# Shifted-window attention with residual, two normalisations and a box-filter ratio

A Trainium2 kernel in raw Bass, and a series of changes to it. Each change is traced through the code, then its result is given.

The kernel unrolls 32 images into 32 slots each, and every engine walks the same slot numbers, picking its work with `units`, `groups`, `images` and `steps`. The sync queue loads tokens into `tok_in`, restacks split bf16 queries and keys, and stores results. TensorE transposes and projects, forms scores and weighted values and sums squares in PSUM banks such as `bankA`, `bankB` and `bankC`, while ScalarE, VectorE and GpSimd evacuate, normalise, do the softmax and box sums, and form the final ratio. Outside TensorE's own matmuls and transposes, counting semaphores such as `xT_made`, `v_kept` and `ratio_made` order every hand-over, including those between consecutive instructions on one engine.

## The inputs

The reference program's inputs, by name, type and shape:

~~~text
x: float32 [32, 56, 56, 96]
L0_conv_qkv_w: float32 [288, 96]
L0_conv_qkv_b: float32 [288]
L0_conv_proj_w: float32 [96, 96]
L0_conv_proj_b: float32 [96]
L0_conv_rel_table: float32 [169, 12]
~~~

## The kernel

This version passes the check below. Parts that the changes do not touch are left out, as marked.

~~~python
from contextlib import ExitStack
import numpy as np
import concourse.bass as bass
from concourse import mybir
F32 = mybir.dt.float32
BF16 = mybir.dt.bfloat16
ALU = mybir.AluOpType
ACT = mybir.ActivationFunctionType
AX = mybir.AxisListType
IMAGES, SIDE, C = 32, 56, 96
WIN, SHIFT, HEADS = 7, 3, 12
L = WIN * WIN
D = C // HEADS
UNITS = SIDE // WIN
PAIRS = SIDE // WIN // 2
STEPS = UNITS * PAIRS
TOK = UNITS * L
HQ = 4
HG = HEADS // HQ
HP = HEADS // 2
HALF = HEADS // 2 * L
SC = HEADS * L
VC = 2 * (D + 1)
GRP = 3
EPS = 1e-5
TINY = 1e-36
ROWS2 = 2 * SIDE
TILES = 4
PW = SIDE + 4
GROUPS = SIDE // (2 * TILES)
GTOK = TILES * ROWS2
ALL_UNITS = IMAGES * UNITS
ALL_STEPS = IMAGES * STEPS
ALL_GROUPS = IMAGES * GROUPS
LOADS = UNITS
LOAD_AT, FILL_AT, STATS_AT, HIGH_AT, LOW_AT = -82, -54, -53, -27, -27
QK_AT, V_AT, O_AT, TURN_O_AT, PROJ_AT, X1_AT, X1_STATS_AT = -15, 0, 6, 7, 8, 9, 11
STAGE_AT = -10
QK_AHEAD, X_AHEAD = (1 - QK_AT) // 4, (2 - FILL_AT) // 4
Y_AT, PAIR_AT, FOUR_AT, BOX_AT = 53, 54, 55, 56
SQ_AT, DEEP_AT, WIDE_AT, RATIO_AT, OUT_AT, STORE_AT = 57, 58, 59, 60, 61, 62
NORM1 = dict(aggr=-25, mean=-24, dev=-24, var=-23, root=-23, scale=-22, weights=-20, high=-20, fold=-19)
NORM2 = dict(aggr=39, mean=48, dev=48, var=49, root=49, scale=50)
FIRST_SLOT, END_SLOT = LOAD_AT, STEPS * (IMAGES - 1) + 4 * GROUPS + STORE_AT
K_ID, K_ROLL, K_BAND, K_GRP = 0, 128, 240, 336
K_MASK = 432
K_HALF = K_MASK + 4 * L
K_WIDE = K_HALF + 2
QN = 64 + L
K_PICK = K_WIDE + ROWS2
K_N = K_PICK + QN
def shape_constants():
    k = np.zeros((128, K_N), np.float32)
    k[:, K_ID:K_ID + 128] = np.eye(128)
    for j in range(2 * SIDE):
# ... lines 56 to 80 left out
    return k
def units(s, at):
    k = s - at
    return [k // 4] if k % 4 == 0 and 0 <= k // 4 < ALL_UNITS else []
def images(s, at):
    k = s - at
    return [k // STEPS] if k % STEPS == 0 and 0 <= k // STEPS < IMAGES else []
def group_of(k):
    m, v = divmod(k - DEEP_AT // 4, UNITS)
    return GROUPS * m + v if 0 <= m < IMAGES and v < GROUPS else None
def groups(s, at):
    k = s - at
    if k % 4:
        return []
    g = group_of(k // 4 + DEEP_AT // 4)
    return [] if g is None else [g]
def steps(j):
    return [j] if 0 <= j < ALL_STEPS else []
def build(nc, x, wT, bias_row, pT, pb_row, flipped, consts, out):
    ctx = ExitStack()
    with ctx:
        def sb(name, shape, dt=F32):
            return ctx.enter_context(nc.sbuf_tensor(name, shape, dt))
        def psum(name, shape):
            return ctx.enter_context(nc.psum_tensor(name, shape, F32))
        def signal(name):
            return ctx.enter_context(nc.semaphore(name))
        K = sb("K", [128, K_N])
        ident = K[:, K_ID:K_ID + 128]
        roll = K[:, K_ROLL:K_ROLL + 2 * SIDE]
        band = K[0:C, K_BAND:K_BAND + C]
        group = K[0:C, K_GRP:K_GRP + C]
        half_of = K[:, K_HALF:K_HALF + 2]
        pick = K[0:QN, K_PICK:K_PICK + QN]
        wide_count = K[0:ROWS2, K_WIDE:K_WIDE + ROWS2]
        WT = sb("WT", [C + 1, 3 * C])
        DG = sb("DG", [C + 1, C + 1])
        WH = [sb(f"WH{i}", [C + 1, 2 * C], BF16) for i in range(2)]
        WL = [sb(f"WL{i}", [C + 1, 2 * C], BF16) for i in range(2)]
        WHV = [sb(f"WHV{i}", [C + 1, C], BF16) for i in range(2)]
        WLV = [sb(f"WLV{i}", [C + 1, C], BF16) for i in range(2)]
        PT = sb("PT", [C + 1, C])
        table = [sb(f"table{i}", [128, SC]) for i in range(4)]
        tok_in = [sb(f"tok_in{i}", [2 * SIDE, 4, C]) for i in range(LOADS)]
        X = [sb(f"X{i}", [C, UNITS * TOK]) for i in range(2)]
        XH = sb("XH", [C + 1, UNITS * TOK + 16], BF16)
        XL = sb("XL", [C + 1, UNITS * TOK + 16], BF16)
        qn = [[sb(f"qn{p}{i}", [C, 2 * TOK], BF16) for i in range(2)] for p in "hl"]
        kn = [[sb(f"kn{p}{i}", [C, 2 * TOK], BF16) for i in range(2)] for p in "hl"]
        QS = [sb(f"QS{i}", [128, HG, 2 * TOK + 16], BF16) for i in range(2)]
        KS = sb("KS", [128, HG, 2 * TOK], BF16)
        KE = [sb(f"KE{i}", [128, HEADS, 2 * TOK], BF16) for i in range(2)]
        V = [sb(f"V{i}", [128, UNITS, HP, 2, D + 1]) for i in range(2)]
        T = [sb(f"T{i}", [128, HEADS, 64]) for i in range(4)]
        MX = [sb(f"MX{i}", [128, HEADS]) for i in range(4)]
        P32 = [sb(f"P32{i}", [128, HEADS, L]) for i in range(3)]
        bias_raw = P32[0][:, :, :].rearrange("p h k -> p (h k)").rearrange("p (k h) -> p k h", h=HEADS)
        rden = sb("rden", [128, PAIRS * HEADS])
        O = [sb(f"O{i}", [128, PAIRS, C]) for i in range(2)]
        OT = sb("OT", [C + 1, TOK])
        X1 = [sb(f"X1{i}", [C, SIDE * SIDE + 8]) for i in range(2)]
        Y = sb("Y", [C, 2 * TILES, PW])
# ... lines 143 to 146 left out
        SQ = sb("SQ", [C, GTOK])
# ... lines 148 to 203 left out
        PE_LINKS, ACT_LINKS = (3, 2), (14, 11)
# ... lines 205 to 220 left out
        def win_order(ap):
            return ap.rearrange("c (w i j) -> c i w j", w=UNITS, i=WIN)
        def image_rows(first, h2, tiles):
            rows = [(first + h2 + 2 * t + SHIFT) % SIDE for t in range(tiles)]
            cut = [t for t in range(1, tiles) if rows[t] < rows[t - 1]]
            edges = [0] + cut + [tiles]
            return [(a, b - a, rows[a]) for a, b in zip(edges[:-1], edges[1:])]
        def unit_runs(u):
            return [(h2, run) for h2 in range(2) for run in image_rows(WIN * u, h2, 4 - h2)]
        def store_runs(v):
            return [(h2, run) for h2 in range(2) for run in image_rows(2 * TILES * v, h2, TILES)]
        def loads_before(U):
            return 16 * sum(len(unit_runs(u % UNITS)) for u in range(U % LOADS, U + 1, LOADS))
        def stores_before(G):
            return 16 + 16 * sum(len(store_runs(k % GROUPS)) for k in range(G % 2, G, 2))
# ... lines 236 to 238 left out
        def _(sp):
            def load(U):
                m, u = divmod(U, UNITS)
                if U >= LOADS:
                    sp.wait_ge(xT_made, U - LOADS + 1)
                for h2, (t, n, row) in unit_runs(u):
                    src = x[m][row:row + 2 * n - 1:2, :, :].rearrange("t w c -> w t c")
                    sp.dma_start(tok_in[U % LOADS][SIDE * h2:SIDE * h2 + SIDE, t:t + n, :], src
                                 ).then_inc(loaded[U % LOADS], 16)
            def stage(S):
                b = S % 2
                sp.wait_ge(kl_made, 2 * S + 2)
                if S:
                    sp.wait_ge(staged, 16 * (3 * HG + HQ) * S)
                for r, part in enumerate((0, 0, 1)):
                    for gq in range(HG):
                        sp.dma_start(KS[r:128:4, gq, :], kn[part][b][32 * gq:32 * gq + 32, :]
                                     ).then_inc(k_stacked, 16)
                sp.wait_ge(ql_made, 2 * S + 2)
                if S >= 2:
                    sp.wait_ge(scores_made, 2 * PAIRS * (S - 1))
                for r, part in enumerate((0, 1, 0)):
                    for gq in range(HG):
                        sp.dma_start(QS[b][r:128:4, gq, 0:2 * TOK], qn[part][b][32 * gq:32 * gq + 32, :]
                                     ).then_inc(staged, 16)
                sp.wait_ge(k_stacked, 16 * 3 * HG * (S + 1))
                for i in range(HQ):
                    rows = slice(32 * i, 32 * i + 32)
                    sp.dma_start(KE[b][rows, i::HQ, :], KS[rows, :, :]).then_inc(staged, 16)
            def store(G):
                m, v = divmod(G, GROUPS)
                sp.wait_ge(out_made, G + 1)
                for h2, (t, n, row) in store_runs(v):
                    dst = out[m][row:row + 2 * n - 1:2, :, :].rearrange("t w c -> w t c")
                    sp.dma_start(dst, tok_out[G % 2][SIDE * h2:SIDE * h2 + SIDE, t:t + n, :]
                                 ).then_inc(stored[G % 2], 16)
            sp.dma_start(K[:, :], consts).then_inc(consts_in, 16)
            sp.wait_ge(pool_fills, LOADS)
            for U in range(UNITS):
                load(U)
            sp.dma_start(WT[0:C, :], wT).then_inc(consts_in, 16)
            sp.dma_start(WT[C:C + 1, :], bias_row).then_inc(consts_in, 16)
            sp.dma_start(PT[0:C, :], pT).then_inc(consts_in, 16)
            sp.dma_start(PT[C:C + 1, :], pb_row).then_inc(consts_in, 16)
            for i in range(2):
                sp.dma_start(tok_out[i][0:1, 0, :], pb_row).then_inc(stored[i], 16)
            sp.wait_ge(pool_fills, LOADS + 1)
            for q in range(L):
                i, j = q // WIN, q % WIN
                src = flipped[WIN - 1 - i:2 * WIN - 1 - i, WIN - 1 - j:2 * WIN - 1 - j, :]
                sp.dma_start(bias_raw[q:q + 65:64, :, :].rearrange("p (i j) h -> p i (j h)", i=WIN),
                             src.rearrange("(o i) j h -> o i (j h)", o=1).broadcast_to([2, WIN, WIN * HEADS])
                             ).then_inc(bias_in, 16)
            sp.wait_ge(dve_fills, len(scores_operands))
            for s in range(FIRST_SLOT, END_SLOT + 1):
                for U in units(s, LOAD_AT):
                    if U >= UNITS:
                        load(U)
                for U in units(s, STAGE_AT - 4):
                    if U % 2:
                        stage(U // 2)
                for G in groups(s, STORE_AT):
                    store(G)
            for i in range(2):
                sp.wait_ge(stored[i], stores_before(ALL_GROUPS + (ALL_GROUPS - i) % 2))
        @block.tensor
        def _(pe):
            def turn_x(U):
                pe.wait_ge(loaded[U % LOADS], loads_before(U))
                k = U - X_AHEAD
                if k >= 0:
                    pe.wait_ge(v_kept, 2 * (k + 1))
                elif U:
                    pe.wait_ge(x_kept, U)
                for t in range(4):
                    at = 2 * SIDE * t
                    mm = pe.transpose(bankA[0:C, at:at + 2 * SIDE], tok_in[U % LOADS][:, t, :], roll[0:2 * SIDE, :])
                mm.then_inc(xT_made, 1)
            def project(dst, col, m, u, done):
                xs = slice(TOK * u, TOK * u + TOK)
                pe.matmul(dst[0:C, 0:TOK], WH[m % 2][:, col:col + C], XH[:, xs], start=True, stop=False)
                pe.matmul(dst[0:C, 0:TOK], WH[m % 2][:, col:col + C], XL[:, xs], start=False, stop=False)
                pe.matmul(dst[0:C, 0:TOK], WL[m % 2][:, col:col + C], XH[:, xs], start=False, stop=True
                          ).then_inc(done, 1)
            def qk(U):
                m, u = divmod(U, UNITS)
                if u == 0:
                    pe.wait_ge(folded, 2 * m + 1)
                pe.wait_ge(xl_made, U + 1)
                if U >= QK_AHEAD + 2:
                    pe.wait_ge(x1_made, U - QK_AHEAD - 1)
                elif U:
                    pe.wait_ge(ql_made, U)
                project(bankB, 0, m, u, q_made)
                G = group_of(U - QK_AHEAD - 1)
                if G is not None:
                    pe.wait_ge(out_made, G + 1)
                elif U:
                    pe.wait_ge(kl_made, U)
                project(bankC, C, m, u, k_made)
            def values(U):
                m, u = divmod(U, UNITS)
                if u == 0:
                    pe.wait_ge(folded, 2 * m + 2)
                pe.wait_ge(xl_made, min(U + 2, ALL_UNITS) if u < UNITS - 1 else U + 1)
                if U >= 2:
                    pe.wait_ge(o_kept, U - 1)
                else:
                    pe.wait_ge(x_kept, U + X_AHEAD)
                for w in range(2):
                    for p in range(PAIRS):
                        at = TOK * u + L * (2 * p + w)
                        xh, xl = XH[:, at:at + L], XL[:, at:at + L]
                        col = (2 * p + w) * C // 2
                        for part, (lhs, rhs) in enumerate(((xh, WHV), (xh, WLV), (xl, WHV))):
                            for h in range(2):
                                wv = rhs[m % 2][:, :].rearrange("c (a h d) -> c a h d", h=2, d=D)
                                mm = pe.matmul(bankA[64 * h:64 * h + L, col:col + C // 2], lhs, wv[:, :, h, :],
                                               start=(part == 0), stop=(part == 2))
                mm.then_inc(v_made, 1)
            def scores(j):
                U, p = divmod(j, PAIRS)
                u = U % UNITS
                if j % (2 * PAIRS) == 0:
                    pe.wait_ge(staged, 16 * (3 * HG + HQ) * (U // 2 + 1))
                if j:
                    pe.wait_ge(biased, j)
                Q, E = QS[u // 2 % 2], KE[u // 2 % 2]
                for w in range(2):
                    at = TOK * (u % 2) + L * (2 * p + w)
                    for gq, h0, h1 in ((0, 0, 4), (1, 4, 6), (1, 6, 8), (2, 8, 12)):
                        bank, col = divmod(h0 * L, HALF)
                        mm = pe.matmul(pS[64 * w:64 * w + 64, bank, col:col + (h1 - h0) * L],
                                       Q[:, gq, at:at + 64], E[:, h0:h1, at:at + L], start=True, stop=True)
                mm.then_inc(scores_made, 1)
            def turn_scores(j):
                pe.wait_ge(shifted, j + 1)
                if j:
                    pe.wait_ge(p_made, j)
                for h in range(HP):
                    c, at = divmod(h, HP // 2)
                    mm = pe.transpose(pP[:, c, QN * at:QN * at + QN], T[j % 4][0:QN, 2 * h:2 * h + 2, :], pick)
                mm.then_inc(turned, 1)
            def times_v(j):
                U, p = divmod(j, PAIRS)
# ... lines 384 to 388 left out
                for h in range(HP):
                    col = VC * (HP * p + h)
                    for w in range(2):
                        mm = pe.matmul(pO[64 * w:64 * w + L, col:col + VC], P32[j % 3][:, 2 * h + w, :],
                                       V[U % 2][:, 2 * p + w, h, :, :], start=True, stop=True)
                mm.then_inc(pv_made, 1)
            def turn_o(U):
                pe.wait_ge(o_made, U + 1)
# ... lines 397 to 402 left out
                for p in range(PAIRS):
                    mm = pe.transpose(bankA[0:C, QN * p:QN * p + QN], O[U % 2][0:QN, p, :], pick)
                mm.then_inc(oT_made, 1)
            def project_o(U):
                pe.wait_ge(o_kept, U + 1)
                G = group_of(U + 1)
                if G is not None:
                    pe.wait_ge(ratio_made, G + 1)
                elif U + 1 + QK_AHEAD < ALL_UNITS:
                    pe.wait_ge(ql_made, U + 2 + QK_AHEAD)
                pe.matmul(bankB[0:C, 0:TOK], PT[:, :], OT[:, :], start=True, stop=True).then_inc(proj_made, 1)
            def norm_mean(m, which):
                pe.wait_ge(norm_aggr[which], m + 1)
                wait_for_values(m, which, "mean")
                pe.matmul(bankA[0:C, 0:1], group, mv[which][:, 0:1], start=True, stop=True
                          ).then_inc(norm_pe[which], 1)
            def norm_variance(m, which):
                pe.wait_ge(norm_act[which], ACT_LINKS[which] * m + 3)
                pe.matmul(bankA[0:C, 0:1], group, g[which][:, V2:V2 + 1], start=True, stop=True
                          ).then_inc(norm_pe[which], 1)
            def norm_weights(m):
                pe.wait_ge(norm_act[0], ACT_LINKS[0] * m + 12)
                wait_for_values(m, 0, "weights")
                pe.matmul(bankA[0:C + 1, 0:3 * C], DG[:, :], WT[:, :], start=True, stop=True
                          ).then_inc(norm_pe[0], 1)
            def wait_for_values(m, which, link):
                for U in units(STEPS * m + (NORM1, NORM2)[which][link], V_AT):
                    pe.wait_ge(v_kept, 2 * U + 2)
            def wait_for_statistics(s):
                for m in images(s - 1, NORM1["var"]):
                    pe.wait_ge(norm_act[0], ACT_LINKS[0] * m + 5)
                for m in images(s - 1, NORM2["var"]):
                    pe.wait_ge(norm_act[1], ACT_LINKS[1] * m + 5)
                for m in images(s - 2, NORM1["weights"]):
                    pe.wait_ge(folded, 2 * m + 2)
            def deep_squares(G):
                k = STEPS * (G // GROUPS) // 4 + G % GROUPS + DEEP_AT // 4
# ... lines 440 to 446 left out
                for t in range(TILES):
                    mm = pe.matmul(bankB[0:ROWS2, C * t:C * t + C], SQ[:, ROWS2 * t:ROWS2 * t + ROWS2], band,
                                   start=True, stop=True)
                mm.then_inc(csq_made, 1)
            def wide_squares(G):
                pe.wait_ge(csq_kept, G + 1)
                pe.matmul(bankB[0:ROWS2, 0:TILES * C], wide_count, csq[:, :], start=True, stop=True
                          ).then_inc(den_made, 1)
            def deep_y(G):
# ... lines 456 to 461 left out
                for t in range(TILES):
                    mm = pe.matmul(bankC[0:ROWS2, C * t:C * t + C], ybox2[:, ROWS2 * t:ROWS2 * t + ROWS2], band,
                                   start=True, stop=True)
                mm.then_inc(num_made, 1)
            def turn_x1(G):
                m, v = divmod(G, GROUPS)
                pe.wait_ge(numt_made, G + 1)
                for t in range(TILES):
                    at = ROWS2 * (TILES * v + t)
                    mm = pe.transpose(bankC[0:ROWS2, C * t:C * t + C], X1[m % 2][0:C, at:at + ROWS2],
                                      ident[0:C, 0:C])
                mm.then_inc(x1T_made, 1)
            pe.wait_ge(consts_in, 16 * 5)
            pe.wait_ge(dve_fills, len(scores_operands) + 1)
# ... lines 476 to 508 left out
        def _(act):
            act.preload_act_table_set("natural_log_exp_and_others")
            def keep_x(U):
                m, u = divmod(U, UNITS)
                act.wait_ge(xT_made, U + 1)
                if U >= 2 * UNITS:
                    act.wait_ge(x1_made, U - 2 * UNITS + 1)
                src = bankA[0:C, 0:TOK].rearrange("c (i w j) -> c i w j", i=WIN, w=UNITS)
                act.activation(win_order(X[m % 2][:, TOK * u:TOK * u + TOK]), src, ACT.Copy).then_inc(x_kept, 1)
            def high_qk(U):
                b, s = U // 2 % 2, slice(TOK * (U % 2), TOK * (U % 2) + TOK)
                act.wait_ge(q_made, U + 1)
                if U >= 4:
                    act.wait_ge(staged, 16 * (3 * HG + HQ) * (U // 2 - 1))
                act.activation(qn[0][b][:, s], bankB[0:C, 0:TOK], ACT.Copy).then_inc(qh_made, 1)
                act.wait_ge(k_made, U + 1)
                act.activation(kn[0][b][:, s], bankC[0:C, 0:TOK], ACT.Copy).then_inc(kh_made, 1)
            def keep_v(U):
                act.wait_ge(v_made, U + 1)
                if U >= 2:
                    act.wait_ge(pv_made, PAIRS * (U - 1))
                for h in range(2):
                    ps = slice(64 * h, 64 * h + L)
                    act.activation(V[U % 2][ps, :, :, h, 0:D],
                                   bankA[ps, 0:PAIRS * C].rearrange("p (w a d) -> p w a d", w=UNITS, d=D), ACT.Copy
                                   ).then_inc(v_kept, 1)
            def exponentials(j):
                act.wait_ge(turned, j + 1)
                if j >= 3:
                    act.wait_ge(pv_made, j - 2)
                src = pP[:, :, 0:3 * QN].rearrange("p c (a q) -> p c a q", q=QN)[:, :, :, 0:2 * L]
                act.activation(P32[j % 3][:, :, :].rearrange("p (c a w) q -> p c a (w q)", c=2, w=2), src, ACT.Exp
                               ).then_inc(p_made, 1)
            def keep_o(U):
                act.wait_ge(oT_made, U + 1)
                if U:
                    act.wait_ge(proj_made, U)
                src = bankA[0:C, 0:PAIRS * QN].rearrange("c (a q) -> c a q", q=QN)[:, :, 0:2 * L]
                act.activation(OT[0:C, :].rearrange("c (a q) -> c a q", q=2 * L), src, ACT.Copy
                               ).then_inc(o_kept, 1)
            def norm_link(m, which, k, ins):
                ins.then_inc(norm_act[which], 1)
                act.wait_ge(norm_act[which], ACT_LINKS[which] * m + k)
            def norm_deviation(m, which):
                gw = g[which]
                act.wait_ge(norm_pe[which], PE_LINKS[which] * m + 1)
                norm_link(m, which, 1, act.activation(gw[:, MINUS_MEAN:MINUS_MEAN + 1], bankA[0:C, 0:1], ACT.Copy,
                                                      scale=-1.0))
                norm_link(m, which, 2, act.activation(gw[:, DEV:DEV + 1], bankA[0:C, 0:1], ACT.Identity,
                                                      scale=-1.0, bias=mv[which][:, 0:1]))
                norm_link(m, which, 3, act.activation(gw[:, V2:V2 + 1], gw[:, DEV:DEV + 1], ACT.Identity,
                                                      scale=gw[:, DEV:DEV + 1], bias=mv[which][:, 1:2]))
            def norm_root(m, which):
                gw = g[which]
                act.wait_ge(norm_pe[which], PE_LINKS[which] * m + 2)
                norm_link(m, which, 4, act.activation(gw[:, VE:VE + 1], bankA[0:C, 0:1], ACT.Identity,
                                                      bias=epsilon[:, 0:1]))
                norm_link(m, which, 5, act.activation(gw[:, LN:LN + 1], bankA[0:C, 0:1], ACT.Ln,
                                                      bias=epsilon[:, 0:1]))
            def norm_scale(m, which):
                gw = g[which]
                def col(i):
                    return gw[:, i:i + 1]
                norm_link(m, which, 6, act.activation(col(R0), col(LN), ACT.Exp, scale=-0.5))
                norm_link(m, which, 7, act.activation(col(SQR), col(R0), ACT.Square))
                norm_link(m, which, 8, act.activation(col(SQV), col(SQR), ACT.Identity, scale=col(VE)))
                norm_link(m, which, 9, act.activation(col(NW), col(SQV), ACT.Identity, scale=-0.5,
                                                      bias=one_half[:, 0:1]))
                if which and m:
                    act.wait_ge(sq_made, GROUPS * m)
                norm_link(m, which, 10, act.activation(col(RS), col(R0), ACT.Identity, scale=col(NW)))
                if which:
                    norm_link(m, 1, 11, act.activation(col(NB), col(MINUS_MEAN), ACT.Identity, scale=col(RS)))
                else:
                    norm_link(m, 0, 11, act.activation(DG[0:C, C:C + 1], col(MINUS_MEAN), ACT.Identity,
                                                       scale=col(RS)))
                    norm_link(m, 0, 12, act.activation(DG[0:C, 0:C], ident[0:C, 0:C], ACT.Identity, scale=col(RS)))
            def high_weights(m):
                act.wait_ge(norm_pe[0], PE_LINKS[0] * m + 3)
                if m >= 2:
                    act.wait_ge(k_made, UNITS * (m - 1))
                norm_link(m, 0, 13, act.activation(WH[m % 2][:, :], bankA[0:C + 1, 0:2 * C], ACT.Copy))
                if m >= 2:
                    act.wait_ge(v_made, UNITS * (m - 1))
                norm_link(m, 0, 14, act.activation(WHV[m % 2][:, :], bankA[0:C + 1, 2 * C:3 * C], ACT.Copy))
            def normalise(G):
                m, v = divmod(G, GROUPS)
                x1 = X1[m % 2][:, GTOK * v:GTOK * v + GTOK].rearrange("c (r w) -> c r w", w=SIDE)
                if v == 0:
                    act.wait_ge(wrapped, (UNITS + 1) * (m + 1))
                if G:
                    act.wait_ge(ybox_step, 3 * G)
                act.activation(Y[:, :, 2:2 + SIDE], x1, ACT.Identity,
                               bias=g[1][:, NB:NB + 1], scale=g[1][:, RS:RS + 1]).then_inc(y_made, 1)
            def square(G):
                m, v = divmod(G, GROUPS)
                if G:
                    act.wait_ge(csq_made, G)
                act.activation(SQ[:, :], X1[m % 2][:, GTOK * v:GTOK * v + GTOK], ACT.Square,
                               bias=g[1][:, NB:NB + 1], scale=g[1][:, RS:RS + 1]).then_inc(sq_made, 1)
            def square_box(G):
                act.wait_ge(ybox_step, 3 * G + 3)
                if G:
                    act.wait_ge(num_made, G)
                act.activation(ybox2[:, :], ybox[:, :], ACT.Square).then_inc(ybox2_made, 1)
            def keep_squares(G):
                act.wait_ge(csq_made, G + 1)
                if G:
                    act.wait_ge(den_made, G)
                act.activation(csq[:, :], bankB[0:ROWS2, 0:TILES * C], ACT.Copy).then_inc(csq_kept, 1)
            def invert(G):
                act.wait_ge(den_made, G + 1)
                if G:
                    act.wait_ge(numt_made, G)
                act.activation(rd[:, :], bankB[0:ROWS2, 0:TILES * C], ACT.Ln, bias=tiny[0:ROWS2, 0:1]
                               ).then_inc(ln_made, 1)
                act.wait_ge(ln_made, G + 1)
                act.activation(rd[:, :], rd[:, :], ACT.Exp, scale=-1.0).then_inc(rd_made, 1)
            act.wait_ge(ones_ended, 1)
            act.wait_ge(dve_setup, 3)
# ... lines 629 to 659 left out
        def _(dve):
            def add_bias(j):
                U, p = divmod(j, PAIRS)
                dve.wait_ge(scores_made, j + 1)
                if j >= 4:
                    dve.wait_ge(turned, j - 3)
                tab = table[2 * (U % UNITS == UNITS - 1) + (p == PAIRS - 1)]
                dve.tensor_tensor(T[j % 4][:, :, 0:L].rearrange("p (b h) k -> p b h k", b=2),
                                  pS[:, :, 0:HALF].rearrange("p b (h k) -> p b h k", k=L),
                                  tab[:, :].rearrange("p (b h k) -> p b h k", b=2, k=L), ALU.add
                                  ).then_inc(biased, 1)
            def maximum(j):
                dve.wait_ge(biased, j + 1)
                dve.tensor_reduce(MX[j % 4][:, :], T[j % 4][:, :, 0:L],
                                  AX.X, ALU.max).then_inc(maxed, 1)
            def low_q(U):
                b, s = U // 2 % 2, slice(TOK * (U % 2), TOK * (U % 2) + TOK)
                dve.wait_ge(qh_made, U + 1)
                dve.tensor_tensor(qn[1][b][:, s], bankB[0:C, 0:TOK], qn[0][b][:, s], ALU.subtract
                                  ).then_inc(ql_made, 1)
            def low_k(U):
                b, s = U // 2 % 2, slice(TOK * (U % 2), TOK * (U % 2) + TOK)
                dve.wait_ge(kh_made, U + 1)
                dve.tensor_tensor(kn[1][b][:, s], bankC[0:C, 0:TOK], kn[0][b][:, s], ALU.subtract
                                  ).then_inc(kl_made, 1)
            got = pO[:, 0:PAIRS * HP * VC].rearrange("p (a d) -> p a d", d=D + 1)
            def invert_sums(U):
                dve.wait_ge(pv_made, PAIRS * U + PAIRS)
                if U:
                    dve.wait_ge(o_made, U)
                dve.reciprocal(rden[:, :], got[:, :, D]).then_inc(rden_made, 1)
            def divide_o(U):
                dve.wait_ge(rden_made, U + 1)
                if U >= 2:
                    dve.wait_ge(oT_made, U - 1)
                dve.tensor_tensor(O[U % 2][:, :, :].rearrange("p a (h d) -> p (a h) d", d=D), got[:, :, 0:D],
                                  rden[:, :].unsqueeze(2).broadcast_to([128, PAIRS * HEADS, D]), ALU.mult
                                  ).then_inc(o_made, 1)
            def add_residual(U):
                m, u = divmod(U, UNITS)
                dve.wait_ge(proj_made, U + 1)
                if m >= 2:
                    dve.wait_ge(x1T_made, GROUPS * (m - 2) + min(u, GROUPS - 1) + 1)
                dst = X1[m % 2][0:C, TOK * u + SHIFT:TOK * u + SHIFT + TOK].rearrange("c (i w j) -> c i w j", i=WIN, j=WIN)
                src = bankB[0:C, 0:TOK].rearrange("c (w i j) -> c i w j", w=UNITS, i=WIN)
                dve.tensor_tensor(dst, src, win_order(X[m % 2][:, TOK * u:TOK * u + TOK]), ALU.add
                                  ).then_inc(x1_made, 1)
            def stats_of_x1(U):
                m, u = divmod(U, UNITS)
                dve.wait_ge(x1_made, U + 1)
                dve.bn_stats(stats[1][:, u, :], X1[m % 2][0:C, TOK * u + SHIFT:TOK * u + SHIFT + TOK]
                             ).then_inc(x1_stats, 1)
            def stats_of_x(U):
                m, u = divmod(U, UNITS)
                dve.wait_ge(x_kept, U + 1)
                dve.bn_stats(stats[0][:, u, :], X[m % 2][:, TOK * u:TOK * u + TOK]).then_inc(x_stats, 1)
            def norm_mean(m, which):
                dve.wait_ge((x_stats, x1_stats)[which], UNITS * (m + 1))
                if m:
                    dve.wait_ge(norm_act[which], ACT_LINKS[which] * m)
                dve.bn_aggr(mv[which][:, :], stats[which][:, :, :].rearrange("c u s -> c (u s)")
                            ).then_inc(norm_aggr[which], 1)
            def fold(m):
                dve.wait_ge(norm_act[0], ACT_LINKS[0] * m + 14)
                dve.tensor_tensor(WL[m % 2][:, :], bankA[0:C + 1, 0:2 * C], WH[m % 2][:, :], ALU.subtract).then_inc(folded, 1)
                dve.tensor_tensor(WLV[m % 2][:, :], bankA[0:C + 1, 2 * C:3 * C], WHV[m % 2][:, :], ALU.subtract
                                  ).then_inc(folded, 1)
            def scale_squares(G):
                dve.wait_ge(rd_made, G + 1)
                dve.scalar_tensor_tensor(out=bankB[0:ROWS2, 0:TILES * C], in0=bankB[0:ROWS2, 0:TILES * C], scalar=TINY,
                                         in1=rd[:, :], op0=ALU.add, op1=ALU.mult).then_inc(dent_made, 1)
            def scale_boxes(G):
                dve.wait_ge(num_made, G + 1)
                if G:
                    dve.wait_ge(out_made, G)
                dve.scalar_tensor_tensor(out=numt[:, :], in0=bankC[0:ROWS2, 0:TILES * C], scalar=TINY,
                                         in1=rd[:, :], op0=ALU.add, op1=ALU.mult).then_inc(numt_made, 1)
            def ratio(G):
                dve.wait_ge(dent_made, G + 1)
                dve.wait_ge(numt_made, G + 1)
                dve.scalar_tensor_tensor(out=numt[:, :], in0=bankB[0:ROWS2, 0:TILES * C], scalar=-2.0, in1=numt[:, :],
                                         op0=ALU.add, op1=ALU.mult).then_inc(ratio_made, 1)
            def result(G):
                dve.wait_ge(x1T_made, G + 1)
                dve.wait_ge(ratio_made, G + 1)
                dve.wait_ge(stored[G % 2], stores_before(G))
                dve.tensor_tensor(tok_out[G % 2][:, :, :].rearrange("p t c -> p (t c)"),
                                  bankC[0:ROWS2, 0:TILES * C], numt[:, :], ALU.subtract).then_inc(out_made, 1)
            def setup_link(k, ins):
                ins.then_inc(dve_setup, 1)
                dve.wait_ge(dve_setup, k)
            def make_tables():
                dve.wait_ge(bias_in, 16 * L)
                setup_link(8, dve.tensor_copy(table[0][:, :].rearrange("p (h k) -> p h k", h=HEADS),
                                              bias_raw[:, :, :].rearrange("p k h -> p h k")))
                for i, t in enumerate((3, 2, 1, 0)):
                    mask = K[:, K_MASK + L * t:K_MASK + L * t + L].unsqueeze(1).broadcast_to([128, HEADS, L])
                    setup_link(9 + i, dve.tensor_tensor(
                        table[t][:, :].rearrange("p (h k) -> p h k", h=HEADS),
                        table[0][:, :].rearrange("p (h k) -> p h k", h=HEADS), mask, ALU.add))
# ... lines 760 to 768 left out
            for b in range(2):
                setup_link(5 + b, dve.tensor_copy(
                    V[b][:, :, :, :, D].rearrange("p w a h -> p (w a) h"),
                    half_of.unsqueeze(1).broadcast_to([128, UNITS * HP, 2])))
            setup_link(7, dve.tensor_copy(DG[C:C + 1, :], K[C:C + 1, K_ID:K_ID + C + 1]))
            for s in range(FIRST_SLOT, END_SLOT + 1):
                if s == -2:
                    make_tables()
                for m in images(s, NORM1["fold"]):
                    fold(m)
                for j in steps(s + 1):
                    add_bias(j)
                for G in groups(s, RATIO_AT):
                    scale_squares(G)
                    scale_boxes(G)
                    ratio(G)
                for U in units(s, X1_AT):
                    add_residual(U)
                for G in groups(s, OUT_AT):
                    result(G)
                for U in units(s, QK_AT + 1):
                    low_k(U)
                for U in units(s, STATS_AT):
                    stats_of_x(U)
                for j in steps(s + 1):
                    maximum(j)
                for U in units(s, QK_AT):
                    low_q(U)
                for U in units(s, O_AT):
                    invert_sums(U)
                    divide_o(U)
                for U in units(s, X1_AT):
                    if U % UNITS == UNITS - 1:
                        stats_of_x1(U)
                for U in units(s, X1_STATS_AT):
                    if U % UNITS < UNITS - 1:
                        stats_of_x1(U)
                for m in images(s, NORM1["aggr"]):
                    norm_mean(m, 0)
                for m in images(s, NORM2["aggr"]):
                    norm_mean(m, 1)
        @block.gpsimd
        def _(pool):
            def high_x(U):
                m, u = divmod(U, UNITS)
                s = slice(TOK * u, TOK * u + TOK)
                pool.wait_ge(x_kept, U + 1)
                if m:
                    pool.wait_ge(v_made, U - UNITS + 1)
                pool.tensor_copy(XH[0:C, s], X[m % 2][:, s]).then_inc(xh_made, 1)
            def low_x(U):
                m, u = divmod(U, UNITS)
                s = slice(TOK * u, TOK * u + TOK)
                pool.wait_ge(xh_made, U + 1)
                pool.tensor_tensor(XL[0:C, s], X[m % 2][:, s], XH[0:C, s], ALU.subtract).then_inc(xl_made, 1)
            def pairs_of_y(G):
                pool.wait_ge(y_made, G + 1)
                pool.tensor_tensor(y2[:, :, 0:SIDE + 3], Y[:, :, 0:SIDE + 3], Y[:, :, 1:SIDE + 4], ALU.add
                                   ).then_inc(ybox_step, 1)
            def fours_of_y(G):
                pool.wait_ge(ybox_step, 3 * G + 1)
                pool.tensor_tensor(y4[:, :, :], y2[:, :, 0:SIDE], y2[:, :, 2:SIDE + 2], ALU.add
                                   ).then_inc(ybox_step, 1)
            def box(G):
                pool.wait_ge(ybox_step, 3 * G + 2)
                if G:
                    pool.wait_ge(ybox2_made, G)
                pool.tensor_tensor(ybox[:, :].rearrange("c (r w) -> c r w", w=SIDE), y4[:, :, :],
                                   Y[:, :, 4:SIDE + 4], ALU.add).then_inc(ybox_step, 1)
            def wrap(U):
# ... lines 839 to 842 left out
                if U:
                    pool.wait_ge(wrapped, (UNITS + 1) * m + u)
                n = WIN if u < UNITS - 1 else WIN - 1
                pool.tensor_copy(of_row[:, WIN * u:WIN * u + n, 0:SHIFT], after[:, WIN * u:WIN * u + n, 0:SHIFT]
                                 ).then_inc(wrapped, 1)
                if n < WIN:
                    end = SIDE * SIDE
                    pool.wait_ge(wrapped, (UNITS + 1) * m + UNITS)
                    pool.tensor_copy(X1[m % 2][0:C, end - SIDE:end - SIDE + SHIFT], X1[m % 2][0:C, end:end + SHIFT]
                                     ).then_inc(wrapped, 1)
            def shift(j):
                pool.wait_ge(maxed, j + 1)
                t = T[j % 4][:, :, 0:L]
                pool.tensor_tensor(t, t, MX[j % 4][:, :].unsqueeze(2).broadcast_to([128, HEADS, L]),
                                   ALU.subtract).then_inc(shifted, 1)
            zero = [*tok_in, P32[0], XL, V[0], V[1], T[0], T[1], T[2], T[3], O[0], O[1], Y]
            one = [XH, OT]
            for t in zero:
                pool.memset(t[tuple([slice(None)] * len(t.shape))], 0.0).then_inc(pool_fills, 1)
            for t in one:
                pool.memset(t[tuple([slice(None)] * len(t.shape))], 1.0).then_inc(pool_fills, 1)
            pool.wait_ge(pool_fills, len(zero) + len(one))
            pool.memset(XH[0:C, UNITS * TOK:], 0.0).then_inc(ones_ended, 1)
            for s in range(FIRST_SLOT, END_SLOT + 1):
                for G in groups(s, BOX_AT):
                    box(G)
                for j in steps(s + 1):
                    shift(j)
                for G in groups(s, PAIR_AT):
                    pairs_of_y(G)
                for G in groups(s, FOUR_AT):
                    fours_of_y(G)
                for U in units(s, HIGH_AT):
                    high_x(U)
                for U in units(s, LOW_AT):
                    low_x(U)
                for U in units(s, X1_STATS_AT + 1):
# ... lines 880 to 884 left out
def kernel(x, L0_conv_qkv_w, L0_conv_qkv_b, L0_conv_proj_w, L0_conv_proj_b, L0_conv_rel_table):
# ... lines 886 to 898 left out
    args = [nc.dram_tensor(k, a.shape, mybir.dt.from_np(a.dtype), kind="ExternalInput").ap()
            for k, a in arrays.items()]
    out = nc.dram_tensor("out", (IMAGES, SIDE, SIDE, C), F32, kind="ExternalOutput").ap()
# ... lines 902 to 905 left out
~~~

## The check

Each version is built for the chip and then run in the instruction-level simulator with its race detector on. The run must end, and the outputs must be finite and agree with the reference within bounds. A version can fail by a data race (a PSUM bank conflict among them), a semaphore race, a deadlock, NaN or inf, wrong values, a read of memory that it has not written, or a refusal by the build. The simulator fills memory that was never written with NaN and refuses most reads of bytes that still belong to an earlier tile.

## Change 1, to the kernel above

~~~diff
--- before.py
+++ after.py
@@ -792,6 +792,12 @@
                     stats_of_x(U)
                 for j in steps(s + 1):
                     maximum(j)
+                for G in groups(s, RATIO_AT):
+                    scale_squares(G)
+                    scale_boxes(G)
+                    ratio(G)
+                for G in groups(s, OUT_AT):
+                    result(G)
                 for U in units(s, QK_AT):
                     low_q(U)
                 for U in units(s, O_AT):
@@ -855,7 +861,7 @@
                 t = T[j % 4][:, :, 0:L]
                 pool.tensor_tensor(t, t, MX[j % 4][:, :].unsqueeze(2).broadcast_to([128, HEADS, L]),
                                    ALU.subtract).then_inc(shifted, 1)
-            zero = [*tok_in, P32[0], XL, V[0], V[1], T[0], T[1], T[2], T[3], O[0], O[1], Y]
+            zero = [P32[0], XL, V[0], V[1], T[0], T[1], T[2], T[3], O[0], O[1], Y]
             one = [XH, OT]
             for t in zero:
                 pool.memset(t[tuple([slice(None)] * len(t.shape))], 0.0).then_inc(pool_fills, 1)
~~~

The change adds a second set of calls to `scale_squares`, `scale_boxes`, `ratio` and `result` after `maximum`, keeping the first set, and drops `tok_in` from the buffers that the pool fills with zero. Two things are to be checked: whether `numt_made`, `ratio_made` and `out_made` rise once per group, as their waits count, and whether every `tok_in` element that `turn_x` reads has been written.

At slot 60 `groups(s, RATIO_AT)` names group 0, and both sets of calls run in that slot with only `maximum(61)` between them. `numt_made`, `ratio_made` and `out_made` therefore each rise by 2 per group, against waits that count one per group. In the first set `ratio(0)` rewrites `numt` and signals `ratio_made`. In the second, `scale_boxes(0)` writes `numt` after waiting only on `num_made`, because `if G:` skips `out_made`. `maximum(61)` waits on `biased` and the second `scale_squares(0)` on `rd_made`; none of these follows `ratio(0)`. The Trainium skill's VectorE page says the flush between two operations is no data-visibility fence, so the two writes of `numt` are unordered. The second `scale_squares` also multiplies `bankB` by `rd` a second time.

`unit_runs` gives `4 - h2` tiles, so rows 56–111 at `t` = 3 are never loaded. `turn_x` reads `tok_in[U % LOADS][:, t, :]` there, and the fill is gone. Those rows hold NaN, and the second multiplication gives wrong values, but the race on `numt` at slot 60 fails the version by itself.

Verdict: it fails with a data race.

Result: the version failed with a data race.

~~~text
RaceCondition: Single-core race (core 0)
WRITE(numt) without proper synchronization with prior op WRITE(numt) which is DVE instruction #275, but this WRITE is only synchronized with DVE instructions through #274.
Prior Instruction I-73013 : DVE TensorScalarPtr wait:S[numt_made]>=1 out=[dt.float32@numt_set:[[384, 112], [1, 384]]] in=[dt.float32@pM1_set:[[512, 112], [1, 384]], -2, dt.float32@numt_set:[[384, 112], [1, 384]]] op0=AluOpType.add reverse0=False op1=AluOpType.mult reverse1=False apply_transpose=False is_tensor_scalar_addr=False is_scalar_tensor_tensor=True is_tensor_tensor_scan=False negate_second_output=False  update:S[ratio_made]++1
[cut]
~~~

## Change 2, to the kernel above

~~~diff
--- before.py
+++ after.py
@@ -37,10 +37,10 @@
 QK_AT, V_AT, O_AT, TURN_O_AT, PROJ_AT, X1_AT, X1_STATS_AT = -15, 0, 6, 7, 8, 9, 11
 STAGE_AT = -10
 QK_AHEAD, X_AHEAD = (1 - QK_AT) // 4, (2 - FILL_AT) // 4
-Y_AT, PAIR_AT, FOUR_AT, BOX_AT = 53, 54, 55, 56
-SQ_AT, DEEP_AT, WIDE_AT, RATIO_AT, OUT_AT, STORE_AT = 57, 58, 59, 60, 61, 62
+Y_AT, PAIR_AT, FOUR_AT, BOX_AT = 49, 50, 51, 52
+SQ_AT, DEEP_AT, WIDE_AT, RATIO_AT, OUT_AT, STORE_AT = 53, 54, 55, 56, 57, 58
 NORM1 = dict(aggr=-25, mean=-24, dev=-24, var=-23, root=-23, scale=-22, weights=-20, high=-20, fold=-19)
-NORM2 = dict(aggr=39, mean=48, dev=48, var=49, root=49, scale=50)
+NORM2 = dict(aggr=39, mean=44, dev=44, var=45, root=45, scale=46)
 FIRST_SLOT, END_SLOT = LOAD_AT, STEPS * (IMAGES - 1) + 4 * GROUPS + STORE_AT
 K_ID, K_ROLL, K_BAND, K_GRP = 0, 128, 240, 336
 K_MASK = 432
~~~

The change runs the second normalisation from its mean onward, and every group stage from `Y_AT` to `STORE_AT`, four slots earlier. Two things are to be checked: whether `group_of` still names the groups whose `ratio_made` and `out_made` free `bankB` and `bankC`, and whether `bankA` is free of other live values whenever `norm_mean` and `norm_variance` write it for the second normalisation.

`DEEP_AT // 4` goes from 14 to 13, `RATIO_AT` to 56 and `OUT_AT` to 57. `project_o(12)`, with its slot at 8 + 48 = 56, asks `group_of(13)`, which is group 0, whose `ratio` is in slot 56. `qk(18)` also asks `group_of(13)`, and its `QK_AT` slot, 72 - 15 = 57, is group 0's `OUT_AT`. The waits for `bankB` and `bankC` still name the right groups.

For `bankA`, `NORM2["mean"]` puts `norm_mean(0, 1)` in slot 44, and `NORM1["weights"]` puts `norm_weights(2)` in slot 64 - 20 = 44. The first writes `bankA[0:C, 0:1]`; the second writes `bankA[0:C + 1, 0:3 * C]`, which contains that column. `norm_weights(2)` waits for `norm_act[0]` at 40 and `v_kept` at 24. The mean's reader, `norm_deviation(0, 1)`, signals `norm_act[1]`, which `wait_for_statistics` asks for only at slot 46. So with the mean issued, TensorE may write the weights while ScalarE reads the mean: an unordered access to one bank and quadrant, which the skill's PSUM page calls a collision.

Verdict: it fails with a data race.

Result: the version failed with a data race.

~~~text
PsumBankConflict: PSUM bank conflict (core 0): Activation READ(pM0) and the earlier PE WRITE(pM0) both use PSUM bank 5, partitions 0-31, and nothing orders them: the earlier instruction is PE instruction #1962 and engine Activation is only synchronized with PE instructions through #1961. Two engines may not access one 2048-byte PSUM bank within the same 32-partition quadrant at the same time, reads included and whether or not their bytes overlap (here partitions 0-96 on PE and 0-95 on Activation): the bank is one single-ported RAM per partition and the hardware does not arbitrate. On trn2 the NEFF runs to completion and NRT reports TRAINIUM_NC_ERROR_TYPE_PSUM_COLLISION (NRT_EXEC_COMPLETED_WITH_ERR, code 1004), a colliding read can return corrupted data and a colliding Activation or DVE write is mostly dropped; measured for every pairing of a PE write, an Activation read or write and a DVE read or write in one block, clean across quadrants and across banks. Order the two with a semaphore wait, or put them on different banks. (neuron-cc's scheduler fences such pairs, in a pass concourse does not run; Tile serializes the accesses to each PSUM bank.)
[cut]
~~~

## Change 3, to the kernel above

~~~diff
--- before.py
+++ after.py
@@ -348,12 +348,12 @@
                 for w in range(2):
                     for p in range(PAIRS):
                         at = TOK * u + L * (2 * p + w)
-                        xh, xl = XH[:, at:at + L], XL[:, at:at + L]
+                        xh, xl = XH[:, at:at + 64], XL[:, at:at + 64]
                         col = (2 * p + w) * C // 2
                         for part, (lhs, rhs) in enumerate(((xh, WHV), (xh, WLV), (xl, WHV))):
                             for h in range(2):
                                 wv = rhs[m % 2][:, :].rearrange("c (a h d) -> c a h d", h=2, d=D)
-                                mm = pe.matmul(bankA[64 * h:64 * h + L, col:col + C // 2], lhs, wv[:, :, h, :],
+                                mm = pe.matmul(bankA[64 * h:64 * h + 64, col:col + C // 2], lhs, wv[:, :, h, :],
                                                start=(part == 0), stop=(part == 2))
                 mm.then_inc(v_made, 1)
             def scores(j):
~~~

The change widens the stationary slices of `XH` and `XL` in `values` from `L` to 64 columns and the `bankA` outputs from `L` to 64 partitions per half. Two things are to be checked: whether the extra columns, padding included, are written before each matmul and left unchanged during it, and whether the extra `bankA` partitions hold nothing still needed.

A unit's last window starts at `TOK * u` + 343, so 64 columns run 15 past the unit. For `u` below 7 these belong to the next unit, and `values` waits for `xl_made` at `min(U + 2, ALL_UNITS)`, which covers it. For `u` = 7 the slice ends at 3151 of 3152 columns. That padding is set by the fills and by the memset signalling `ones_ended`, on which ScalarE waits before the chain `x_kept`, `xh_made`, `xl_made`. Unit U + 1's columns are next rewritten by `high_x(U + 9)`, which waits for `v_made` at U + 2, after both readers; `low_x` follows `xh_made`.

`keep_v` reads only `slice(64 * h, 64 * h + L)`. The earlier code already wrote columns 0–383 on partitions 0–48 and 64–112. `turn_x`, `turn_o` and the norm links place values from partition 0 and column 0 up to partition 95 or 96, so a live value would already lie under those writes. By the skill's PSUM page a group's first matmul clears the written bits over whole quadrants: 49 rows and 64 rows both cover two.

Verdict: it passes the check.

Result: the version passed the check.

## Change 4, on top of change 3

~~~diff
--- before.py
+++ after.py
@@ -33,14 +33,14 @@
 ALL_STEPS = IMAGES * STEPS
 ALL_GROUPS = IMAGES * GROUPS
 LOADS = UNITS
-LOAD_AT, FILL_AT, STATS_AT, HIGH_AT, LOW_AT = -82, -54, -53, -27, -27
+LOAD_AT, FILL_AT, STATS_AT, HIGH_AT, LOW_AT = -78, -50, -49, -27, -27
 QK_AT, V_AT, O_AT, TURN_O_AT, PROJ_AT, X1_AT, X1_STATS_AT = -15, 0, 6, 7, 8, 9, 11
 STAGE_AT = -10
 QK_AHEAD, X_AHEAD = (1 - QK_AT) // 4, (2 - FILL_AT) // 4
-Y_AT, PAIR_AT, FOUR_AT, BOX_AT = 53, 54, 55, 56
-SQ_AT, DEEP_AT, WIDE_AT, RATIO_AT, OUT_AT, STORE_AT = 57, 58, 59, 60, 61, 62
-NORM1 = dict(aggr=-25, mean=-24, dev=-24, var=-23, root=-23, scale=-22, weights=-20, high=-20, fold=-19)
-NORM2 = dict(aggr=39, mean=48, dev=48, var=49, root=49, scale=50)
+Y_AT, PAIR_AT, FOUR_AT, BOX_AT = 45, 46, 47, 48
+SQ_AT, DEEP_AT, WIDE_AT, RATIO_AT, OUT_AT, STORE_AT = 49, 50, 51, 52, 53, 54
+NORM1 = dict(aggr=-21, mean=-20, dev=-20, var=-19, root=-19, scale=-18, weights=-16, high=-16, fold=-15)
+NORM2 = dict(aggr=39, mean=40, dev=40, var=41, root=41, scale=42)
 FIRST_SLOT, END_SLOT = LOAD_AT, STEPS * (IMAGES - 1) + 4 * GROUPS + STORE_AT
 K_ID, K_ROLL, K_BAND, K_GRP = 0, 128, 240, 336
 K_MASK = 432
@@ -115,8 +115,8 @@
         wide_count = K[0:ROWS2, K_WIDE:K_WIDE + ROWS2]
         WT = sb("WT", [C + 1, 3 * C])
         DG = sb("DG", [C + 1, C + 1])
-        WH = [sb(f"WH{i}", [C + 1, 2 * C], BF16) for i in range(2)]
-        WL = [sb(f"WL{i}", [C + 1, 2 * C], BF16) for i in range(2)]
+        WH = sb("WH", [C + 1, 2 * C], BF16)
+        WL = sb("WL", [C + 1, 2 * C], BF16)
         WHV = [sb(f"WHV{i}", [C + 1, C], BF16) for i in range(2)]
         WLV = [sb(f"WLV{i}", [C + 1, C], BF16) for i in range(2)]
         PT = sb("PT", [C + 1, C])
@@ -311,14 +311,15 @@
                 elif U:
                     pe.wait_ge(x_kept, U)
                 for t in range(4):
-                    at = 2 * SIDE * t
-                    mm = pe.transpose(bankA[0:C, at:at + 2 * SIDE], tok_in[U % LOADS][:, t, :], roll[0:2 * SIDE, :])
+                    n = 2 * SIDE if t < 3 else SIDE
+                    mm = pe.transpose(bankA[0:C, 2 * SIDE * t:2 * SIDE * t + n], tok_in[U % LOADS][0:n, t, :],
+                                      roll[0:n, 0:n])
                 mm.then_inc(xT_made, 1)
-            def project(dst, col, m, u, done):
+            def project(dst, col, u, done):
                 xs = slice(TOK * u, TOK * u + TOK)
-                pe.matmul(dst[0:C, 0:TOK], WH[m % 2][:, col:col + C], XH[:, xs], start=True, stop=False)
-                pe.matmul(dst[0:C, 0:TOK], WH[m % 2][:, col:col + C], XL[:, xs], start=False, stop=False)
-                pe.matmul(dst[0:C, 0:TOK], WL[m % 2][:, col:col + C], XH[:, xs], start=False, stop=True
+                pe.matmul(dst[0:C, 0:TOK], WH[:, col:col + C], XH[:, xs], start=True, stop=False)
+                pe.matmul(dst[0:C, 0:TOK], WH[:, col:col + C], XL[:, xs], start=False, stop=False)
+                pe.matmul(dst[0:C, 0:TOK], WL[:, col:col + C], XH[:, xs], start=False, stop=True
                           ).then_inc(done, 1)
             def qk(U):
                 m, u = divmod(U, UNITS)
@@ -329,13 +330,13 @@
                     pe.wait_ge(x1_made, U - QK_AHEAD - 1)
                 elif U:
                     pe.wait_ge(ql_made, U)
-                project(bankB, 0, m, u, q_made)
+                project(bankB, 0, u, q_made)
                 G = group_of(U - QK_AHEAD - 1)
                 if G is not None:
                     pe.wait_ge(out_made, G + 1)
                 elif U:
                     pe.wait_ge(kl_made, U)
-                project(bankC, C, m, u, k_made)
+                project(bankC, C, u, k_made)
             def values(U):
                 m, u = divmod(U, UNITS)
                 if u == 0:
@@ -585,9 +586,9 @@
                     norm_link(m, 0, 12, act.activation(DG[0:C, 0:C], ident[0:C, 0:C], ACT.Identity, scale=col(RS)))
             def high_weights(m):
                 act.wait_ge(norm_pe[0], PE_LINKS[0] * m + 3)
-                if m >= 2:
-                    act.wait_ge(k_made, UNITS * (m - 1))
-                norm_link(m, 0, 13, act.activation(WH[m % 2][:, :], bankA[0:C + 1, 0:2 * C], ACT.Copy))
+                if m:
+                    act.wait_ge(k_made, UNITS * m)
+                norm_link(m, 0, 13, act.activation(WH[:, :], bankA[0:C + 1, 0:2 * C], ACT.Copy))
                 if m >= 2:
                     act.wait_ge(v_made, UNITS * (m - 1))
                 norm_link(m, 0, 14, act.activation(WHV[m % 2][:, :], bankA[0:C + 1, 2 * C:3 * C], ACT.Copy))
@@ -721,7 +722,7 @@
                             ).then_inc(norm_aggr[which], 1)
             def fold(m):
                 dve.wait_ge(norm_act[0], ACT_LINKS[0] * m + 14)
-                dve.tensor_tensor(WL[m % 2][:, :], bankA[0:C + 1, 0:2 * C], WH[m % 2][:, :], ALU.subtract).then_inc(folded, 1)
+                dve.tensor_tensor(WL[:, :], bankA[0:C + 1, 0:2 * C], WH[:, :], ALU.subtract).then_inc(folded, 1)
                 dve.tensor_tensor(WLV[m % 2][:, :], bankA[0:C + 1, 2 * C:3 * C], WHV[m % 2][:, :], ALU.subtract
                                   ).then_inc(folded, 1)
             def scale_squares(G):
@@ -778,20 +779,20 @@
                     fold(m)
                 for j in steps(s + 1):
                     add_bias(j)
-                for G in groups(s, RATIO_AT):
-                    scale_squares(G)
-                    scale_boxes(G)
-                    ratio(G)
                 for U in units(s, X1_AT):
                     add_residual(U)
-                for G in groups(s, OUT_AT):
-                    result(G)
                 for U in units(s, QK_AT + 1):
                     low_k(U)
                 for U in units(s, STATS_AT):
                     stats_of_x(U)
                 for j in steps(s + 1):
                     maximum(j)
+                for G in groups(s, RATIO_AT):
+                    scale_squares(G)
+                    scale_boxes(G)
+                    ratio(G)
+                for G in groups(s, OUT_AT):
+                    result(G)
                 for U in units(s, QK_AT):
                     low_q(U)
                 for U in units(s, O_AT):
@@ -855,7 +856,7 @@
                 t = T[j % 4][:, :, 0:L]
                 pool.tensor_tensor(t, t, MX[j % 4][:, :].unsqueeze(2).broadcast_to([128, HEADS, L]),
                                    ALU.subtract).then_inc(shifted, 1)
-            zero = [*tok_in, P32[0], XL, V[0], V[1], T[0], T[1], T[2], T[3], O[0], O[1], Y]
+            zero = [P32[0], XL, V[0], V[1], T[0], T[1], T[2], T[3], O[0], O[1], Y]
             one = [XH, OT]
             for t in zero:
                 pool.memset(t[tuple([slice(None)] * len(t.shape))], 0.0).then_inc(pool_fills, 1)
~~~

The change moves the load, normalisation and group slots, keeps single `WH` and `WL` buffers, shortens the last transpose in `turn_x`, drops the `tok_in` fills and moves the `ratio` and `result` calls after `maximum`. Two things are to be checked: whether every read of `WH` and `WL` for one image precedes their rewriting, and whether `turn_x` reads only written `tok_in` rows and yields all `TOK` columns.

`project` reads `WH` and `WL`, and the key projection's last matmul signals `k_made`. The query projection precedes it, and the skill's TensorE page says matmuls complete in program order. `high_weights(m)` waits for `k_made` at `UNITS * m`, so all 8m units of earlier images have finished reading. `fold(m)` rewrites `WL` after `norm_act[0]` at 14m + 14, hence after that same wait. `qk` at `u == 0` waits for `folded` at 2m + 1, so new reads follow both writes, and `fold(m)` has read `WH` by then. No circle arises: unit 8m - 1 has its `QK_AT` slot at 32m - 19, ahead of `high` at 32m - 16.

Loads fill rows 0–55 for four tiles and rows 56–111 for three. `turn_x` reads 112 rows for `t` below 3 and 56 for `t` = 3, after `loads_before(U)`, so each row read was loaded. The output is 3 × 112 + 56 = 392 = `TOK` columns, all that `keep_x` takes. In the version it starts from, `roll` sent the dropped rows to columns 392–447, which `keep_x` does not take, so they added nothing to columns 336–391.

The slot moves keep `bankA` in order: `wait_for_statistics` asks for `norm_act[1]` at 5 in slot 42, after `NORM2["var"]` at 41 and before image 2's `NORM1["mean"]` in slot 64 - 20 = 44. `DEEP_AT // 4` becomes 12, so `project_o(11)` in slot 52 and `qk(17)` in slot 53 ask `group_of(12)`, group 0, whose `RATIO_AT` and `OUT_AT` are those slots.

Verdict: it passes the check.

Result: the version passed the check.

## Change 5, to the kernel above

~~~diff
--- before.py
+++ after.py
@@ -37,10 +37,10 @@
 QK_AT, V_AT, O_AT, TURN_O_AT, PROJ_AT, X1_AT, X1_STATS_AT = -15, 0, 6, 7, 8, 9, 11
 STAGE_AT = -10
 QK_AHEAD, X_AHEAD = (1 - QK_AT) // 4, (2 - FILL_AT) // 4
-Y_AT, PAIR_AT, FOUR_AT, BOX_AT = 53, 54, 55, 56
-SQ_AT, DEEP_AT, WIDE_AT, RATIO_AT, OUT_AT, STORE_AT = 57, 58, 59, 60, 61, 62
+Y_AT, PAIR_AT, FOUR_AT, BOX_AT = 45, 46, 47, 48
+SQ_AT, DEEP_AT, WIDE_AT, RATIO_AT, OUT_AT, STORE_AT = 49, 50, 51, 52, 53, 54
 NORM1 = dict(aggr=-25, mean=-24, dev=-24, var=-23, root=-23, scale=-22, weights=-20, high=-20, fold=-19)
-NORM2 = dict(aggr=39, mean=48, dev=48, var=49, root=49, scale=50)
+NORM2 = dict(aggr=39, mean=40, dev=40, var=41, root=41, scale=42)
 FIRST_SLOT, END_SLOT = LOAD_AT, STEPS * (IMAGES - 1) + 4 * GROUPS + STORE_AT
 K_ID, K_ROLL, K_BAND, K_GRP = 0, 128, 240, 336
 K_MASK = 432
~~~

The change runs the second normalisation from its mean onward, and every group stage from `Y_AT` to `STORE_AT`, eight slots earlier. Two things are to be checked: whether each `norm_mean` and `norm_variance` result in `bankA` is read before another image's normalisation overwrites it, and whether `normalise` and `square` find `X1` and the `RS` and `NB` columns complete for their image.

With `NORM2["mean"]` at 40, image 0's second normalisation calls for `norm_mean(0, 1)` in slot 40. `NORM1["mean"]` is -24, so image 2's first normalisation has `norm_mean(2, 0)` in slot 64 - 24 = 40 as well. Both write `bankA[0:C, 0:1]`, and both wait for `v_kept` at 22. Beyond that, one waits for `norm_aggr[1]` at 1 and the other for `norm_aggr[0]` at 3. Neither waits for the other's reader: `norm_deviation(2, 0)` signals `norm_act[0]`, and `wait_for_statistics` asks for it at 33 only in slot 42. With `norm_mean(2, 0)` issued, TensorE can therefore overwrite column 0 with image 0's mean while ScalarE reads image 2's. The skill's PSUM page makes that a bank collision, and the mean can also be wrong. `norm_variance` meets the same overlap one slot later, at 41.

For `X1`, `normalise` still waits for `wrapped` at 9(m + 1), the nine copies that `wrap` makes for each image, whatever its slot. `RS` and `NB` are links 10 and 11 at slot 42, each awaited by `norm_link`, ahead of `Y_AT` at 45. This place holds.

Verdict: it fails with a data race.

Result: the version failed with a data race.

~~~text
PsumBankConflict: PSUM bank conflict (core 0): Activation READ(pM0) and the earlier PE WRITE(pM0) both use PSUM bank 5, partitions 0-31, and nothing orders them: the earlier instruction is PE instruction #1793 and engine Activation is only synchronized with PE instructions through #1792. Two engines may not access one 2048-byte PSUM bank within the same 32-partition quadrant at the same time, reads included and whether or not their bytes overlap (here partitions 0-95 on PE and 0-95 on Activation): the bank is one single-ported RAM per partition and the hardware does not arbitrate. On trn2 the NEFF runs to completion and NRT reports TRAINIUM_NC_ERROR_TYPE_PSUM_COLLISION (NRT_EXEC_COMPLETED_WITH_ERR, code 1004), a colliding read can return corrupted data and a colliding Activation or DVE write is mostly dropped; measured for every pairing of a PE write, an Activation read or write and a DVE read or write in one block, clean across quadrants and across banks. Order the two with a semaphore wait, or put them on different banks. (neuron-cc's scheduler fences such pairs, in a pass concourse does not run; Tile serializes the accesses to each PSUM bank.)
[cut]
~~~

## Change 6, on top of change 4

~~~diff
--- before.py
+++ after.py
@@ -273,7 +273,6 @@
                     sp.dma_start(dst, tok_out[G % 2][SIDE * h2:SIDE * h2 + SIDE, t:t + n, :]
                                  ).then_inc(stored[G % 2], 16)
             sp.dma_start(K[:, :], consts).then_inc(consts_in, 16)
-            sp.wait_ge(pool_fills, LOADS)
             for U in range(UNITS):
                 load(U)
             sp.dma_start(WT[0:C, :], wT).then_inc(consts_in, 16)
@@ -282,7 +281,7 @@
             sp.dma_start(PT[C:C + 1, :], pb_row).then_inc(consts_in, 16)
             for i in range(2):
                 sp.dma_start(tok_out[i][0:1, 0, :], pb_row).then_inc(stored[i], 16)
-            sp.wait_ge(pool_fills, LOADS + 1)
+            sp.wait_ge(pool_fills, 1)
             for q in range(L):
                 i, j = q // WIN, q % WIN
                 src = flipped[WIN - 1 - i:2 * WIN - 1 - i, WIN - 1 - j:2 * WIN - 1 - j, :]
~~~

The change removes the sync queue's wait on `pool_fills` before the first loads and lowers the wait before the `bias_raw` transfers from `LOADS + 1` to 1. Two things are to be checked: whether `pool_fills` at 1 means that the fill of `P32[0]` has finished, and whether the first loads into `tok_in` need no ordering against any pool fill.

In the version it starts from, `zero` begins with `P32[0]`, and the loop over `zero` issues that memset first, with `.then_inc(pool_fills, 1)`. The skill's GpSimd page says an instruction completes once all eight cores are done, and that each core takes the next instruction only after its share of the previous one. The first of the 13 increments is therefore that of `P32[0]`, so a count of 1 means its fill has landed. `bias_raw` is a view of `P32[0]`, and the 49 transfers write only partitions `q` and `q + 64` of it, so they touch no other filled buffer.

The first loads are units 0–7, each into its own `tok_in[U % LOADS]`, and `if U >= LOADS:` gives them no reuse to wait for. `zero` and `one` list `P32[0]`, `XL`, `V`, `T`, `O`, `Y`, `XH` and `OT`; `tok_in` is absent, so no fill writes the loads' destination. The constant transfers that follow go to `WT`, `PT` and `tok_out`, absent from both lists too. `turn_x` still waits for `loads_before(U)` before reading.

Verdict: it passes the check.

Result: the version passed the check.
